# Moving the next-to-last output part into the last batch's scatter, with a shared PSUM tag and deferred adds

A Trainium2 kernel in Tile, reviewed for correctness before it was run.

## The reference

~~~python
import numpy as np
import jax
import jax.numpy as jnp
def _softmax(x, axis=-1):
    return jax.nn.softmax(x, axis=axis)
def _gelu(x):
    return jax.nn.gelu(x, approximate=True)
def _silu(x):
    return jax.nn.silu(x)
def _sigmoid(x):
    return jax.nn.sigmoid(x)
def _layernorm(x, axis=-1, eps=1e-05):
    m = jnp.mean(x, axis=axis, keepdims=True)
    v = jnp.var(x, axis=axis, keepdims=True)
    return (x - m) / jnp.sqrt(v + eps)
def _scatter_add(tgt, idx, src, axis=0):
    return tgt.at[idx].add(src)
def _segment_sum(src, seg, n):
    return jax.ops.segment_sum(src, seg, n)
kernel_name = 'mk_gnn_preln_d1_gnn_r8_49c34e'
def setup_inputs(seed: int=0):
    np.random.seed(seed)
    _w = jnp.asarray
    def _rec_inputs():
        import jax
        import jax.numpy as jnp
        _gk = jax.random.key(seed)
        x = -0.000202 + 1 * jax.random.normal(jax.random.fold_in(_gk, 1), (12500, 128), jnp.float32)
        _s = jax.random.randint(jax.random.fold_in(_gk, 2), (200000,), 0, 12500, jnp.int32)
        _d = jax.random.randint(jax.random.fold_in(_gk, 3), (200000,), 0, 12500, jnp.int32)
        _loop = jnp.arange(12500, dtype=jnp.int32)
        src = jnp.concatenate([_s, _d, _loop])
        dst = jnp.concatenate([_d, _s, _loop])
        _o = jnp.argsort(dst, stable=True)
        src = src[_o]
        dst = dst[_o]
        edge_attr_64 = 0.000155561 + 1.00019 * jax.random.normal(jax.random.fold_in(_gk, 11), (412500, 64), jnp.float32)
        return (x, src, dst, edge_attr_64)
    x, src, dst, edge_attr_64 = _rec_inputs()
    def _L0_gnn_setup():
        import jax, jax.numpy as jnp
        import numpy as np
        N_NODES, N_EDGES = (6250, 75000)
        NODE_DIM, EDGE_DIM = (128, 64)
        H, HD = (4, 32)
        key = jax.random.key(seed)
        k = jax.random.split(key, 6)
        node_features = jax.random.normal(k[0], (N_NODES, NODE_DIM), jnp.float32)
        edge_indices = jax.random.randint(k[1], (2, N_EDGES), 0, N_NODES, jnp.int32)
        edge_features = jax.random.normal(k[2], (N_EDGES, EDGE_DIM), jnp.float32)
        W_node = jax.random.normal(k[3], (H * HD, NODE_DIM), jnp.float32) / np.sqrt(NODE_DIM).astype(np.float32)
        W_edge = jax.random.normal(k[4], (H * HD, EDGE_DIM), jnp.float32) / np.sqrt(EDGE_DIM).astype(np.float32)
        a = jax.random.normal(k[5], (H, 3 * HD), jnp.float32)
        return {'node_features': node_features, 'edge_indices': edge_indices, 'edge_features': edge_features, 'W_node': W_node, 'W_edge': W_edge, 'a': a}
    _L0_gnn_all = _L0_gnn_setup()
    _L0_gnn_in = {k: v for k, v in _L0_gnn_all.items() if k in ('W_node', 'W_edge', 'a')}
    del _L0_gnn_all
    return {'x': x, 'src': src, 'dst': dst, 'edge_attr_64': edge_attr_64, 'L0_gnn_W_node': _L0_gnn_in['W_node'], 'L0_gnn_W_edge': _L0_gnn_in['W_edge'], 'L0_gnn_a': _L0_gnn_in['a']}
def reference(x, src, dst, edge_attr_64, L0_gnn_W_node, L0_gnn_W_edge, L0_gnn_a):
    import jax
    import jax.numpy as jnp
    def _L0_gnn_ref(node_features, edge_indices, edge_features, W_node, W_edge, a):
        import jax, jax.numpy as jnp
        import numpy as np
        N_NODES, N_EDGES = (6250, 75000)
        NODE_DIM, EDGE_DIM = (128, 64)
        H, HD = (4, 32)
        num_nodes = node_features.shape[0]
        num_edges = edge_indices.shape[1]
        h = (node_features @ W_node.T).reshape(num_nodes, H, HD)
        e = (edge_features @ W_edge.T).reshape(num_edges, H, HD)
        src, tgt = (edge_indices[0], edge_indices[1])
        h_src = h[src]
        h_tgt = h[tgt]
        att_in = jnp.concatenate([h_src, h_tgt, e], axis=-1)
        att = jnp.sum(att_in * a, axis=-1)
        att = jnp.where(att > 0, att, 0.2 * att)
        m = jnp.maximum(jax.ops.segment_max(att, tgt, num_segments=num_nodes), 0.0)
        ex = jnp.exp(att - m[tgt])
        ones = jnp.ones((num_edges,), node_features.dtype)
        deg = jax.ops.segment_sum(ones, tgt, num_segments=num_nodes)
        denom = jax.ops.segment_sum(ex, tgt, num_segments=num_nodes) + (num_edges - deg)[:, None] * jnp.exp(-m)
        w = ex / denom[tgt]
        h_prime = jax.ops.segment_sum(w[:, :, None] * h_src, tgt, num_segments=num_nodes)
        return h_prime.reshape(num_nodes, H * HD)
    edge_index = jnp.stack([src, dst])
    h = jnp.maximum(_layernorm(x, axis=-1), 0.0)
    x = x + _L0_gnn_ref(h, edge_index, edge_attr_64, L0_gnn_W_node, L0_gnn_W_edge, L0_gnn_a)
    return x
_drawn_inputs = setup_inputs
def setup_inputs(seed=0):
    import zlib
    import numpy as np
    out = dict(_drawn_inputs(seed))
    spreads = {}
    factors = {}
    for name, (base, spread) in spreads.items():
        noise = np.random.default_rng([zlib.crc32(name.encode()), seed]).standard_normal(out[name].shape)
        drawn = base * np.exp(spread * noise) if base else spread * noise
        out[name] = jnp.asarray(drawn.astype(out[name].dtype))
    for name, factor in factors.items():
        out[name] = (out[name] * factor).astype(out[name].dtype)
    return out
~~~

## The kernel before

This version passed the check below.

Parts that the change does not touch are left out, as marked.

~~~python
from contextlib import ExitStack
import concourse.bass as bass
import concourse.tile as tile
from concourse import mybir
from concourse.bass import ds
from concourse.masks import make_identity
from concourse._compat import with_exitstack
F32 = mybir.dt.float32
BF16 = mybir.dt.bfloat16
I32 = mybir.dt.int32
AF = mybir.ActivationFunctionType
OP = mybir.AluOpType
AX = mybir.AxisListType
ENG = mybir.EngineType
P = 128
N = 12500
D = 128
E = 412500
K = 64
H = 4
HD = D // H
T = 7
CE = T * P
CT = 2 * T
NCH = -(-E // CE)
LAST = -(-(E - (NCH - 1) * CE) // P)
SB = 4
CB = 2 * SB
NBT = -(-NCH // CB)
NSC = NBT * SB
NC2 = NSC * 2
COLS = NSC * CT
HALF = 4 * P
MB = 2
MC = MB * CB
W = 32
G = 3
NB = -(-N // P)
NQ = NB * (P // W)
GB = 7
XB = 9
XS = 3
R = CB * H
NQT = P // R
AW = HD + 3
HB = HD + 1
EROW = H * AW
ROW = EROW + H
BUF = max(CE, MC * 2 * AW, CB * H * AW)
BANKS = 2
BIG = 2.0**100
EPS = 1e-5
# ... lines 53 to 86 left out
):
    nc = tc.nc
    NG = -(-NC2 // P)
    const = ctx.enter_context(tc.tile_pool(name="const", bufs=1))
    dram = ctx.enter_context(tc.tile_pool(name="dram", bufs=1, space=bass.MemoryType.DRAM))
    table = dram.tile([NB * P, ROW], F32, name="table")
    pens = dram.tile([NC2, CE + 1], F32, name="pens")
    ident = const.tile([P, P], F32, name="ident")
    make_identity(nc, ident)
    rsame = const.tile([P, W], F32, name="rsame")
    tsel = const.tile([P, P // W], F32, name="tsel")
    riota = const.tile([P, W], F32, name="riota")
    nc.gpsimd.iota(riota, pattern=[[1, W]], base=0, channel_multiplier=0,
                   allow_small_or_imprecise_dtypes=True)
    eps = const.tile([P, 1], F32, name="eps")
    nc.gpsimd.memset(eps, EPS)
    rcol = const.tile([P, 1], F32, name="rcol")
    floor = const.tile([P, NC2], F32, name="floor")
    acc = const.tile([P, NQ, AW], F32, name="acc")
    lastm = const.tile([P, NC2, 2], F32, name="lastm")
    new = const.tile([P, NC2], F32, name="new")
    nid = const.tile([P, NC2 // 4], F32, name="nid")
    q0 = const.tile([1, NC2], I32, name="q0")
    least_i = const.tile([1, NC2], I32, name="least_i")
    wa3 = const.tile([P, SB, R], F32, name="wa3")
    ext = const.tile([P, NG, 2], F32, name="ext")
    base = const.tile([1, NC2], F32, name="base")
    bad = const.tile([1, NC2], F32, name="bad")
    left_row = const.tile([1, NSC], F32, name="left_row")
    down = const.tile([1, NSC], F32, name="down")
    nc.gpsimd.iota(down, pattern=[[-1, NSC]], base=NSC, channel_multiplier=0,
                   allow_small_or_imprecise_dtypes=True)
    total = const.tile([1, 1], I32, name="total")
    twb = const.tile([P, 2, 2, R], F32, name="twb")
    nc.gpsimd.memset(twb, 0.0)
    gate = const.tile([P, 1], F32, name="gate")
    sums = const.tile([W, 1], F32, name="sums")
    carry_m = const.tile([P, 1], F32, name="carry_m")
    nc.gpsimd.memset(carry_m, 0.0)
    carry = const.tile([P, AW - 1], F32, name="carry")
    nc.gpsimd.memset(carry, 0.0)
    indices = ctx.enter_context(tc.tile_pool(name="indices", bufs=3))
    def index(b):
        got = []
        for what, name in ((src, "src"), (dst, "dst")):
            t = indices.tile([P, SB * CT], I32, name=name)
            nc.sync.dma_start(t, what[:, b * SB * CT:(b + 1) * SB * CT])
            got.append(t)
        return got
    with (
        tc.manual_schedule(),
        tc.tile_pool(name="prep1", bufs=1) as p1,
        tc.tile_pool(name="prep2", bufs=2) as p2,
        tc.tile_pool(name="prep_ps", bufs=2, space=bass.MemoryType.PSUM) as pps,
    ):
        wn = p1.tile([P, D], F32, name="wn")
        nc.scalar.dma_start(wn, w_node)
        we = p1.tile([P, 2, K], F32, name="we")
        for s in range(2):
            nc.scalar.dma_start(we[:, s, :], w_edge)
        ac = p1.tile([P, 3], F32, name="ac")
        nc.scalar.dma_start(ac, a_col)
        first = p1.tile([P, 1], F32, name="first")
        nc.scalar.activation(first, eps, AF.Sqrt)
        pid = p1.tile([P, 1], I32, name="pid")
        nc.gpsimd.iota(pid, pattern=[[0, 1]], base=0, channel_multiplier=1)
        pr = p1.tile([P, 2], I32, name="pr")
        nc.vector.tensor_scalar(pr[:, 0:1], pid, W - 1, None, op0=OP.bitwise_and)
        nc.vector.tensor_scalar(pr[:, 1:2], pid, 5, None, op0=OP.arith_shift_right)
        prf = p1.tile([P, 2], F32, name="prf")
# ... lines 157 to 162 left out
        wall = p1.tile([P, ROW], F32, name="wall")
        nc.gpsimd.memset(wall, 0.0)
        rises, pens_sb = [], []
        def load_extents():
            for g in range(NG):
                n = min(P, NC2 - g * P)
                dch = p1.tile([P, CE], I32, name=f"dch{g}")
                nc.sync.dma_start(dch[:n, :], dstc[g * P:g * P + n, :])
                rise = p1.tile([P, CE - 1], I32, name=f"rise{g}")
                pen = p1.tile([P, CE + 1], F32, name=f"pen{g}")
                nc.gpsimd.memset(pen, -BIG)
                rises.append((dch, rise))
                pens_sb.append(pen)
        def extent(g):
            n = min(P, NC2 - g * P)
# ... lines 178 to 187 left out
        def load_rows(b0, n):
            full = min(n, (N - b0 * P) // P)
            s = Rows()
            s.b0, s.n = b0, n
            s.x = p2.tile([P, XB, D], F32, name="xg", bufs=5)
            nc.sync.dma_start(s.x[:, :full, :],
                              x[b0 * P:(b0 + full) * P, :].rearrange("(b p) d -> p b d", p=P))
            if full < n:
                nc.gpsimd.memset(s.x[:, full, :], 0.0)
                rest = N - (b0 + full) * P
                nc.sync.dma_start(s.x[:rest, full, :], x[(b0 + full) * P:N, :])
            s.stats = p2.tile([P, XB, 2, 3], F32, name="stats", bufs=5)
            s.units = []
            for i0 in range(0, n, XS):
                u = Rows()
                u.s, u.i0, u.m = s, i0, min(XS, n - i0)
                s.units.append(u)
            return s
        def measure(u):
            s = u.s
            for i in range(u.i0, u.i0 + u.m):
                nc.vector.bn_stats(s.stats[:, i, :, :].rearrange("p a b -> p (a b)"), s.x[:, i, :])
            if u is not s.units[-1]:
                return
            n = s.n
            tot = p2.tile([P, XB, 2], F32, name="tot", bufs=5)
            nc.vector.tensor_tensor(tot[:, :n, :], s.stats[:, :n, 0, 1:], s.stats[:, :n, 1, 1:], op=OP.add)
            dif = p2.tile([P, XB], F32, name="dif", bufs=5)
# ... lines 216 to 218 left out
            s.mean2, s.var = tot[:, :n, 0], dif[:, :n]
            measured.append(s)
        def root(s):
            n = s.n
            s.rstd = p2.tile([P, XB], F32, name="rstd", bufs=5)
            nc.scalar.activation(s.rstd[:, :n], s.var, AF.Sqrt, bias=eps, scale=1.0 / D)
            rooted.append(s)
        def deviate(s):
            n = s.n
            nc.vector.reciprocal(s.rstd[:, :n], s.rstd[:, :n])
            s.shift = p2.tile([P, XB], F32, name="shift", bufs=5)
            nc.vector.scalar_tensor_tensor(s.shift[:, :n], s.mean2, -0.5, s.rstd[:, :n], op0=OP.mult, op1=OP.mult)
        def normalize(u):
            s = u.s
            u.hn = p2.tile([P, XS, D], F32, name="hn", bufs=3)
            for i in range(u.m):
                k = slice(u.i0 + i, u.i0 + i + 1)
                if i == XS - 1 and u.i0 < 2 * XS:
                    nc.vector.tensor_scalar(u.hn[:, i, :], s.x[:, k, :].rearrange("p b d -> p (b d)"),
                                            s.rstd[:, k], s.shift[:, k], op0=OP.mult, op1=OP.add)
                else:
                    nc.scalar.activation(u.hn[:, i, :], s.x[:, k, :].rearrange("p b d -> p (b d)"), AF.Identity,
                                         scale=s.rstd[:, k], bias=s.shift[:, k])
        def turn(u):
            pt = pps.tile([P, XS, P], F32, name="pt")
# ... lines 244 to 246 left out
        def keep_turned(u):
            u.hT = p2.tile([P, XS, P], F32, name="hT", bufs=3)
            nc.vector.tensor_scalar(u.hT[:, :u.m, :], u.pt[:, :u.m, :], 0.0, None, op0=OP.max)
        def project(u):
            u.ph = pps.tile([P, XS, ROW], F32, name="ph")
            for i in range(u.m):
                nc.tensor.matmul(u.ph[:, i, :], u.hT[:, i, :], wall, start=True, stop=True)
        def keep_rows(u):
            s = u.s
            if u is s.units[0]:
                s.rows = p2.tile([P, XB, ROW], F32, name="rows")
            rows = s.rows[:, u.i0:u.i0 + u.m, :]
            nc.scalar.copy(rows, u.ph[:, :u.m, :])
            nc.gpsimd.memset(rows[:, :, :EROW].rearrange("p b (h k) -> p b h k", h=H)[:, :, :, HD:HD + 2], 1.0)
            return s if u is s.units[-1] else None
        def write(s):
            nc.scalar.dma_start(table[s.b0 * P:(s.b0 + s.n) * P, :].rearrange("(b p) c -> p b c", p=P),
                                s.rows[:, :s.n, :])
        starts = [sum(sizes[:i]) for i in range(len(sizes))]
        groups, units, measured, rooted = [], [], [], []
        def load_next():
            if len(groups) < len(sizes):
                s = load_rows(starts[len(groups)], sizes[len(groups)])
                groups.append(s)
                units.extend(s.units)
        for _ in range(5):
# ... lines 273 to 282 left out
        a_diag = p1.tile([P, 3, H], F32, name="a_diag")
        nc.vector.tensor_tensor(a_diag, ac[:, :, None].to_broadcast([P, 3, H]),
                                tsel[:, None, :].to_broadcast([P, 3, H]), op=OP.mult)
        pw = pps.tile([P, D], F32, name="pw", bufs=1)
        nc.tensor.transpose(pw, wn, ident)
        wall_h = wall[:, :EROW].rearrange("p (h k) -> p h k", h=H)
        nc.vector.tensor_copy(wall_h[:, :, :HD], pw.rearrange("p (h d) -> p h d", h=H))
        pa = pps.tile([P, 2 * H], F32, name="pw", bufs=1)
        nc.tensor.matmul(pa, wn, a_diag[:, 0:2, :].rearrange("p j h -> p (j h)"), start=True, stop=True)
        nc.vector.tensor_copy(wall_h[:, :, AW - 1], pa[:, :H])
        nc.vector.tensor_copy(wall[:, EROW:], pa[:, H:])
        full = None
        k = -2
        while k < len(units):
# ... lines 297 to 308 left out
            if k + 2 < len(units):
                turn(units[k + 2])
                u = units[k + 2]
                if u is u.s.units[-1]:
                    load_next()
            full = keep_rows(units[k]) if 0 <= k else None
            if k + ahead < len(units):
                measure(units[k + ahead])
# ... lines 317 to 324 left out
        pe = pps.tile([P, H], F32, name="pw", bufs=1)
        nc.tensor.matmul(pe, we.rearrange("p s k -> p (s k)"), a_diag[:, 2, :], start=True, stop=True)
        for s in range(2):
            for j in range(SB):
# ... lines 329 to 332 left out
        pb = [pps.tile([P, NC2], F32, name=f"pb{k}", bufs=1) for k in range(2)]
        for k in range(2):
            for g in range(NG):
                n = min(P, NC2 - g * P)
                nc.tensor.matmul(pb[k][:, g * P:g * P + n], ext[:n, g, k:k + 1].to_broadcast([n, P]),
                                 ident[:n, :n], start=True, stop=True)
        low = p1.tile([P, NC2], F32, name="low")
        nc.vector.tensor_copy(low, pb[0])
        top = p1.tile([P, NC2], F32, name="top")
        nc.vector.tensor_tensor_scan(top, low, low, 0.0, op0=OP.max, op1=OP.max)
        off = p1.tile([P, NC2], F32, name="off")
# ... lines 344 to 348 left out
        bi = p1.tile([P, NC2], I32, name="bi")
        nc.vector.tensor_copy(bi, top)
        nc.vector.tensor_copy(least_i, bi[0:1, :])
        bl = p1.tile([P, NC2], I32, name="bl")
        nc.vector.tensor_scalar(bl, bi, 5, None, op0=OP.arith_shift_right)
        nc.vector.tensor_copy(q0, bl[0:1, :])
        qn = p1.tile([P, NC2], F32, name="qn")
        nc.vector.tensor_copy(qn, bl)
        bm = p1.tile([P, NC2], F32, name="bm")
        nc.vector.tensor_scalar(bl, bi, W - 1, None, op0=OP.bitwise_and)
        nc.vector.tensor_copy(bm, bl)
        later = p1.tile([P, NC2], F32, name="later")
# ... lines 361 to 364 left out
        last = p1.tile([P, NC2], F32, name="last")
        nc.vector.memset(last, 1.0)
        nc.vector.tensor_copy(last[:, :NCH - 1], new[:, 1:NCH])
        nc.vector.tensor_scalar(new[:, 1:], new[:, 1:], -BIG, None, op0=OP.mult)
        nc.vector.tensor_tensor(lastm[:, :, 1], last, later, op=OP.mult)
# ... lines 370 to 375 left out
    work = stack.enter_context(tc.tile_pool(name="work", bufs=1))
    even = stack.enter_context(tc.tile_pool(name="even", bufs=1))
    ps = stack.enter_context(tc.tile_pool(name="ps", bufs=1, space=bass.MemoryType.PSUM))
    bank = ps.tile([P, T * R + W + GB * 4 + NC2 // 4], F32, name="exr")
    ex_ps = bank[:, :T * R].rearrange("p (t r) -> p t r", t=T)
    rows_ps = bank[:, T * R:T * R + W]
    em_ps = bank[:, T * R + W:T * R + W + GB * 4]
    nid_ps = bank[:, T * R + W + GB * 4:]
    nc.scalar.copy(rows_ps, riota)
    nc.scalar.copy(nid_ps, nid)
    hot = work.tile([P, T, CB, W], F32, name="hot")
    class Batch:
        pass
    def load(s):
        c0 = s.b * CB
        s.eft = work.tile([P, SB, CE], F32, name="eft")
        nc.sync.dma_start(s.eft, ef[s.b * SB:(s.b + 1) * SB, :, :].rearrange("j p e -> p j e"))
        s.mem = work.tile([P, 2, CE], F32, name="mem")
# ... lines 394 to 396 left out
        _, at = nc.values_load_multi_w_load_instructions(
            least_i[0:1, c0:c0 + CB], engines=[ENG.SP], min_val=0, max_val=NB * P - W,
            skip_runtime_bounds_check_because="a dst is at most N, and N + W at most NB * P")
        for i, v in enumerate(at):
            r = (i % 4) * W
            nc.sync.dma_start(twb[r:r + W, s.b % 2, i // 4, i * H:(i + 1) * H], table[ds(v, W), EROW:])
        s.hs = (work if s.b % 2 else even).tile([P, SB * CT, ROW], F32, name="hs")
        s.tiles = []
        for t in range(T):
            for sc in range(s.b * SB, (s.b + 1) * SB):
                held = tiles_of(sc) + [0, 0]
                for c in range(2):
                    i = (sc - s.b * SB) * CT + c * T + t
                    if t < held[c]:
                        s.tiles.append(i)
                    else:
                        nc.vector.memset(s.hs[:, i, :], 0.0)
    def gather(s, sums=None):
        if sums is not None:
            nc.gpsimd.tensor_copy(gate[:W, :], sums)
        for i in s.tiles:
# ... lines 418 to 420 left out
    def load_pen(s):
        s.pen = work.tile([R, CE + 1], F32, name="pen")
        rows = pens[s.b * CB:(s.b + 1) * CB, :]
        nc.sync.dma_start(s.pen, rows[:, None, :].to_broadcast([CB, H, CE + 1]))
    def begin(s):
        for k in range(2):
            pair = 2 * s.b + k
            nc.vector.tensor_tensor(s.mem[:, k, :], s.mem[:, k, :].bitcast(I32),
                                    nid_ps[:, pair:pair + 1].to_broadcast([P, CE]), op=OP.is_equal)
        s.z = ps.tile([R, CE], F32, name="z")
        for part in (slice(0, HALF), slice(HALF, CE)):
            for j in range(SB):
                nc.tensor.matmul(s.z[:, part], wa3[:, j, :], s.eft[:, j, part], start=(j == 0), stop=False)
        for part in (slice(0, HALF), slice(HALF, CE)):
            for k in range(2):
                nc.tensor.matmul(s.z[:, part], twb[:, s.b % 2, k, :], s.mem[:, k, part], start=False,
                                 stop=(k == 1))
        dk = work.tile([P, SB * CT], I32, name="dk")
        nc.vector.tensor_scalar(dk, s.dst, W - 1, None, op0=OP.bitwise_and)
        key = work.tile([P, SB * CT], F32, name="key")
        nc.vector.tensor_tensor(key.rearrange("p (c t) -> p c t", t=T), s.dst.rearrange("p (c t) -> p c t", t=T),
                                floor[:, s.b * CB:(s.b + 1) * CB, None].to_broadcast([P, CB, T]), op=OP.subtract)
        nc.vector.tensor_scalar(key, key, float(W), float(W), op0=OP.is_ge, op1=OP.mult)
        nc.vector.tensor_tensor(key, key, dk, op=OP.add)
        for q0 in range(0, s.chunks, 2):
            k = key[:, q0 * T:q0 * T + CT].rearrange("p (q t) -> p q t", t=T)
            nc.vector.tensor_tensor(hot[:, :, q0:q0 + 2, :].rearrange("p t q r -> p q t r"),
                                    rows_ps[:, None, None, :].to_broadcast([P, 2, T, W]),
                                    k[:, :, :, None].to_broadcast([P, 2, T, W]), op=OP.is_equal)
    def weigh(s):
        zst = work.tile([P, T, R], F32, name="zst")
        nc.vector.transpose(zst.rearrange("p t i -> p (t i)"),
                            s.hs[:, :, :EROW].rearrange("p (q t) (h k) -> p t q h k", t=T, h=H)[:, :, :, :, AW - 1])
        att = work.tile([P, BUF], F32, name="a")[:R, :CE]
# ... lines 455 to 460 left out
        up = ps.tile([P, BANKS * 512], F32, name="up")[:R, :CE]
        nc.vector.tensor_tensor_scan(up, s.pen[:, :CE], s.z, 0.0, op0=OP.add, op1=OP.max)
        m = work.tile([P, BUF], F32, name="m")[:R, :CE]
        nc.vector.tensor_tensor_scan(m[:, ::-1], s.pen[:, CE:0:-1], up[:, ::-1], 0.0, op0=OP.add, op1=OP.max)
        nc.vector.tensor_tensor(att, s.z, m, op=OP.subtract)
        both = work.tile([P, 2, T, R], F32, name="both")
        for g in range(NQT):
            nc.scalar.activation(both[g * R:(g + 1) * R, 0, :, :], grouped(att, g), AF.Exp)
        for g in range(NQT):
            nc.vector.scalar_tensor_tensor(both[g * R:(g + 1) * R, 1, :, :], grouped(s.pen[:, 1:], g), -1.0 / BIG,
                                           grouped(m, g), op0=OP.mult, op1=OP.mult)
        nc.vector.transpose(ex_ps.rearrange("p t r -> p (t r)"), both[:, 0, :, :].rearrange("p t r -> p (t r)"))
        nc.vector.transpose(s.hs[:, :, :EROW].rearrange("p (q t) (h k) -> p t q h k", t=T, h=H)[:, :, :, :, AW - 1],
                            both[:, 1, :, :].rearrange("p t r -> p (t r)"))
    def scatter(s):
        by_chunk = s.hs[:, :, :EROW].rearrange("p (q t) k -> p q t k", t=T)
        held = [n for j in range(SB) for n in tiles_of(s.b * SB + j)]
        step = G if s.b + 2 < NBT else 1
        for q0 in range(0, s.chunks, step):
            w = min(step, s.chunks - q0)
            for q in range(q0, q0 + w):
                n = held[q]
                rows = by_chunk[:, q, :n, :].rearrange("p t (h k) -> p t h k", h=H)[:, :, :, :HB]
                nc.vector.tensor_tensor(
                    rows, rows, ex_ps[:, :n, q * H:(q + 1) * H, None].to_broadcast([P, n, H, HB]), op=OP.mult)
            pa = ps.tile([P, G * H * AW], F32, name="pa", bufs=2)
            n = held[q0 + w - 1]
            order = [0, *range(n, T if w > 1 else n), *range(1, n)]
            for i in order:
                v = w if i < n else w - 1
                nc.tensor.matmul(pa[:v * W, :v * H * AW], hot[:, i, q0:q0 + v, :].rearrange("p q r -> p (q r)"), by_chunk[:, q0:q0 + v, i, :],
                                 start=(i == order[0]), stop=(i == order[-1]))
            collect(s, q0, w, pa)
    merged = {}
    def collect(s, q0, w, pa):
        first, last = merge_of(s.b)
        if s.b + 2 < NBT and q0 + w == s.chunks:
            nc.scalar.copy(sums, pa[:W, 0:1])
        if s.b == first and q0 == 0:
            n = chunks_of(first, last)
            r = work.tile([P, AW * (MC + 1)], F32, name="r")
            merged["r"] = r[:, :AW * (n + 1)].rearrange("p (d c) -> p d c", d=AW)
        for q in range(w):
            at = 1 + (s.b - first) * CB + q0 + q
            for h in range(H):
                to = merged["r"][h * W:(h + 1) * W, :, at]
                k = (q * H + h) * AW
                if s.b == NBT - 1 and q0 + w == s.chunks and h % 2:
                    nc.vector.tensor_copy(to, pa[q * W:(q + 1) * W, k:k + AW])
                else:
                    nc.scalar.copy(to, pa[q * W:(q + 1) * W, k:k + AW])
    def merge(c0, n):
        r = merged["r"]
        flat = (AW - 1) * (n + 1)
        f = ps.tile([P, BANKS * 512], F32, name="up")[:, :flat].rearrange("p (d c) -> p d c", d=AW - 1)
        nc.vector.memset(f[:, :, 0], 0.0)
        m = r[:, AW - 1, 1:n + 1]
        run = work.tile([P, MC + 1], F32, name="run")
        nc.vector.tensor_copy(run[:, 0:1], carry_m)
        mc = work.tile([P, MC], F32, name="mc")
# ... lines 521 to 524 left out
        dif = work.tile([P, 2, MC], F32, name="dif")
        nc.vector.tensor_tensor(dif[:, 0, :n], run[:, 0:n], run[:, 1:n + 1], op=OP.subtract)
        nc.vector.tensor_tensor(dif[:, 0, :n], dif[:, 0, :n], new[:, c0:c0 + n], op=OP.add)
        nc.vector.tensor_tensor(dif[:, 1, :n], m, run[:, 1:n + 1], op=OP.subtract)
        nc.scalar.activation(f[:, :HD + 1, 1:n + 1], dif[:, 0, None, :n].to_broadcast([P, HD + 1, n]), AF.Exp)
        scale = work.tile([P, MC], F32, name="scale")
        nc.scalar.activation(scale[:, :n], dif[:, 1, :n], AF.Exp)
        nc.vector.tensor_scalar(f[:, HD + 1, 1:n + 1], new[:, c0:c0 + n], 1.0 / BIG, 1.0, op0=OP.mult, op1=OP.add)
        nc.vector.tensor_copy(r[:, :AW - 1, 0], carry)
        part = r[:, :HD + 1, 1:n + 1]
        nc.vector.tensor_tensor(part, part, scale[:, None, :n].to_broadcast([P, HD + 1, n]), op=OP.mult)
        val = work.tile([P, CE], F32, name="up")[:, :flat].rearrange("p (d c) -> p d c", d=AW - 1)
        nc.vector.tensor_tensor_scan(val.rearrange("p d c -> p (d c)"), f.rearrange("p d c -> p (d c)"),
# ... lines 538 to 540 left out
        put = work.tile([P, BUF], F32, name="a")[:, :MC * 2 * AW].rearrange("p (c j d) -> p c j d", c=MC, j=2)
        here = ps.tile([P, MC, 2], F32, name="here")[:, :n, :]
# ... lines 543 to 545 left out
        for k in range(2):
            nc.vector.tensor_tensor(put[:, :n, k, :AW - 1], val[:, :, 1:n + 1].rearrange("p d c -> p c d"),
                                    here[:, :, k:k + 1].to_broadcast([P, n, AW - 1]), op=OP.mult)
        for i0 in range(0, n, CB):
            k = min(CB, n - i0)
            _, got = nc.values_load_multi_w_load_instructions(
                q0[0:1, c0 + i0:c0 + i0 + k], engines=[ENG.DVE], min_val=0, max_val=NQ - 2,
                skip_runtime_bounds_check_because="a dst is at most N, so its column is at most N // W")
            for i, v in enumerate(got):
                cols = acc[:, ds(v, 2), :]
                nc.vector.tensor_tensor(cols, cols, put[:, i0 + i, :, :], op=OP.add)
    def count_windows():
        nc.vector.memset(ext[:, :, 1], 0.0)
        for g in range(NG):
            n = min(P, NC2 - g * P)
            dch = work.tile([P, CE], I32, name="up")
            nc.sync.dma_start(dch[:n, :], dstc[g * P:g * P + n, :])
            nc.vector.tensor_reduce(ext[:n, g, 1:2], dch[:n, :], AX.X, OP.max)
        far = work.tile([P, NG], I32, name="far")
        nc.vector.tensor_tensor(far, ext[:, :, 1], ext[:, :, 0], op=OP.subtract)
        nc.vector.tensor_scalar(far, far, 5, None, op0=OP.arith_shift_right)
        more = work.tile([P, NG], F32, name="more")
        nc.vector.tensor_copy(more, far)
        row = ps.tile([1, NC2], F32, name="here")
        for g in range(NG):
            n = min(P, NC2 - g * P)
            nc.tensor.matmul(row[:, g * P:g * P + n], more[:n, g:g + 1], ident[:n, :n], start=True, stop=True)
        both = work.tile([1, NC2], F32, name="both")
        nc.vector.tensor_tensor(both, row, bad, op=OP.add)
        by_step = both.rearrange("p (s c) -> p s c", c=2)
        nc.vector.tensor_tensor(left_row, by_step[:, :, 0], by_step[:, :, 1], op=OP.max)
        sum_f = work.tile([1, 1], F32, name="sum_f")
        nc.vector.tensor_reduce(sum_f, left_row, AX.X, OP.add)
        need = work.tile([P, CE], F32, name="up")[0:1, :NC2]
        nc.vector.memset(need, 0.0)
        for b0, n, b in parts():
            c = (b + 1) * CB
            if c < NCH:
                nc.vector.memset(need[:, c:c + 1], float((b0 + n) * (P // W)))
        nc.vector.tensor_tensor(both, q0, need, op=OP.is_lt)
        more_f = work.tile([1, 1], F32, name="more_f")
        nc.vector.tensor_reduce(more_f, both, AX.X, OP.add)
        nc.vector.tensor_scalar(more_f, more_f, 1.0, None, op0=OP.min)
        nc.vector.tensor_tensor(total, more_f, sum_f, op=OP.max)
    def finish(pool, psum, tag, em, b0, n, by_act=False):
        q = slice(b0 * 4, (b0 + n) * 4)
        full = min(n, (N - b0 * P) // P)
        left = N - (b0 + full) * P
        xg = pool.tile([P, GB, D], F32, name="xg")
        nc.sync.dma_start(xg[:, :full, :], x[b0 * P:(b0 + full) * P, :].rearrange("(b p) d -> p b d", p=P))
        if full < n:
            nc.vector.memset(xg[:, full, :], 0.0)
            nc.sync.dma_start(xg[:left, full, :], x[(b0 + full) * P:N, :])
        em = em[:, :n * 4]
        nc.scalar.activation(em, acc[:, q, AW - 1], AF.Exp, scale=-1.0)
        rest = pool.tile([P, GB * 4], F32, name="rest")[:, :n * 4]
        nc.vector.tensor_scalar(rest, acc[:, q, HD + 1], -1.0, float(E), op0=OP.mult, op1=OP.add)
        nc.vector.tensor_tensor(em, em, rest, op=OP.mult)
        nc.vector.tensor_tensor(em, em, acc[:, q, HD], op=OP.add)
        nc.vector.reciprocal(em, em)
        wgt = pool.tile([P, BUF], F32, name="a")[:, :GB * 4 * HD].rearrange("p (q d) -> p q d", d=HD)
        nc.vector.tensor_tensor(wgt[:, :n * 4, :], acc[:, q, :HD], em[:, :, None].to_broadcast([P, n * 4, HD]),
                                op=OP.mult)
        w4 = wgt.rearrange("p (b s) d -> p b s d", s=4)
        po = psum.tile([P, 2, 512], F32, name=tag)[:, :, :2 * GB * HD].rearrange("p k (h b d) -> p k h b d", h=2, d=HD)
        for h in range(H):
            for s in range(4):
                if by_act:
                    nc.scalar.copy(po[s * W:(s + 1) * W, h // 2, h % 2, :n, :], w4[h * W:(h + 1) * W, :n, s, :])
                    continue
                nc.tensor.matmul(po[s * W:(s + 1) * W, h // 2, h % 2, :n, :],
                                 ident[:, h * W:(h + 1) * W], w4[:, :n, s, :], start=True, stop=True,
                                 tile_position=(0, s * W))
        for k in range(2):
            cols = xg[:, :n, k * 2 * HD:(k + 1) * 2 * HD].rearrange("p b (h d) -> p h b d", d=HD)
            nc.vector.tensor_tensor(cols, po[:, k, :, :n, :], cols, op=OP.add)
        def store():
            nc.sync.dma_start(out[b0 * P:(b0 + full) * P, :].rearrange("(b p) d -> p b d", p=P), xg[:, :full, :])
            if full < n:
                nc.sync.dma_start(out[(b0 + full) * P:N, :], xg[:left, full, :])
        return store
    batches = {}
    def batch(b):
        if b not in batches:
            s = batches[b] = Batch()
            s.b = b
            s.chunks = min(CB, NCH - b * CB)
        return batches[b]
    stores = []
    with tc.manual_schedule():
        for b in range(-1, NBT):
            if b == -1:
                for k in range(2):
                    batch(k).src, batch(k).dst = early[k]
                load_pen(batch(0))
            elif b + 2 < NBT:
                batch(b + 2).src, batch(b + 2).dst = index(b + 2)
            if b + 1 < NBT:
                load(batch(b + 1))
                gather(batch(b + 1), sums if b >= 1 else None)
            if b >= 0:
                s = batch(b)
                weigh(s)
                if b + 1 < NBT:
                    load_pen(batch(b + 1))
                for store in stores:
                    store()
                stores.clear()
                scatter(s)
            if b + 1 < NBT:
                begin(batch(b + 1))
            if b >= 0:
                first, last = merge_of(b)
                if b == last:
                    merge(first * CB, chunks_of(first, last))
                del batches[b]
            if b == 3:
                count_windows()
            for b0, n, behind in parts():
                if behind == b:
                    stores.append(finish(work, ps, "up", em_ps, b0, n, b + 2 < NBT))
        for store in stores:
            store()
    stack.close()
    stack = ctx.enter_context(ExitStack())
    work = stack.enter_context(tc.tile_pool(name="rest", bufs=1))
    ps = stack.enter_context(tc.tile_pool(name="rest_ps", bufs=1, space=bass.MemoryType.PSUM))
    def window():
        neg_big = work.tile([P, 1], F32, name="neg_big")
        nc.vector.memset(neg_big, -BIG)
        ones = work.tile([1, P], F32, name="ones")
        nc.vector.memset(ones, 1.0)
        rsum = work.tile([P, P // W, W], F32, name="rsum")
        nc.vector.tensor_copy(rsum, rsame[:, None, :].to_broadcast([P, P // W, W]))
        tn = work.tile([P, NB, H], F32, name="tn")
        nc.sync.dma_start(tn, table[:, EROW:].rearrange("(b p) h -> p b h", p=P))
        tq = work.tile([P, NQ], F32, name="tq")
        for s in range(P // W):
            ptn = ps.tile([P, NB], F32, name="pz")
            for h in range(H):
                nc.tensor.matmul(ptn[h * W:(h + 1) * W, :], ident[s * W:(s + 1) * W, s * W:(s + 1) * W],
                                 tn[s * W:(s + 1) * W, :, h], start=True, stop=True,
                                 tile_position=(s * W, h * W))
            nc.vector.tensor_copy(tq.rearrange("p (b s) -> p b s", s=P // W)[:, :, s], ptn)
        hit = work.tile([1, NSC], F32, name="hit")
        nc.vector.scalar_tensor_tensor(hit, left_row, 0.0, down, op0=OP.is_gt, op1=OP.mult)
        first = work.tile([1, 1], F32, name="first")
        nc.vector.tensor_reduce(first, hit, AX.X, OP.max)
        sel = work.tile([1, NSC], F32, name="sel")
        nc.vector.tensor_scalar(sel, down, first, None, op0=OP.is_equal)
        got = work.tile([1, 3], F32, name="got")
# ... lines 697 to 701 left out
        start = work.tile([1, 2], F32, name="start")
        nc.vector.scalar_tensor_tensor(start, got[:, 0:1].to_broadcast([1, 2]), float(W), got[:, 1:3],
                                       op0=OP.mult, op1=OP.add)
        none = work.tile([1, 1], F32, name="none")
        nc.vector.tensor_scalar(none, first, 0.0, 1e6, op0=OP.is_equal, op1=OP.mult)
        nc.vector.tensor_scalar(start, start, none, None, op0=OP.add)
        vals = work.tile([1, 3], I32, name="vals")
        nc.vector.tensor_scalar(first, first, -1.0, float(NSC), op0=OP.mult, op1=OP.add)
        nc.vector.tensor_scalar(vals[:, 0:1], first, float(NSC - 1), None, op0=OP.min)
        low = work.tile([1, 2], F32, name="low")
# ... lines 712 to 717 left out
        eft = work.tile([P, CE], F32, name="eft")
        nc.sync.dma_start(eft, ef[ds(sc, 1), :, :].rearrange("o p e -> p (o e)"))
        src_w = work.tile([P, CT], I32, name="src_w")
        nc.sync.dma_start(src_w, src.rearrange("p (s t) -> p s t", t=CT)[:, ds(sc, 1), :])
        dw = work.tile([P, CT], I32, name="dst_w")
        nc.sync.dma_start(dw, dst.rearrange("p (s t) -> p s t", t=CT)[:, ds(sc, 1), :])
        hs = work.tile([P, CT, ROW], F32, name="hs")
# ... lines 725 to 729 left out
        pst = ps.tile([P, 2], F32, name="pz")
        nc.tensor.matmul(pst, ones, start, start=True, stop=True)
        stc = work.tile([P, 2], F32, name="stc")
        nc.vector.tensor_copy(stc, pst)
        rel = work.tile([P, 2, T], F32, name="rel")
        nc.vector.tensor_tensor(rel, dw.rearrange("p (c t) -> p c t", c=2),
                                stc[:, :, None].to_broadcast([P, 2, T]), op=OP.subtract)
        far = work.tile([P, 2, T], F32, name="far")
# ... lines 738 to 741 left out
        key_w = work.tile([P, CT], F32, name="key_w")
        nc.vector.tensor_tensor(key_w, far.rearrange("p c t -> p (c t)"), dw, op=OP.add)
        sti = work.tile([P, 2], I32, name="sti")
        nc.vector.tensor_copy(sti, stc)
        nc.vector.tensor_scalar(sti, sti, W - 1, None, op0=OP.bitwise_and)
        rem = work.tile([P, 2], F32, name="rem")
        nc.vector.tensor_copy(rem, sti)
        mask = work.tile([P, 2, 2], F32, name="mask")
        nc.vector.tensor_scalar(mask[:, :, 0], rem, rcol, None, op0=OP.is_le)
        nc.vector.tensor_scalar(mask[:, :, 1], rem, rcol, None, op0=OP.is_gt)
        hmask = work.tile([P, 2, H, 2], F32, name="hmask")
        nc.vector.tensor_tensor(hmask, mask[:, :, None, :].to_broadcast([P, 2, H, 2]),
                                tsel[:, None, :, None].to_broadcast([P, 2, H, 2]), op=OP.mult)
        hot = work.tile([P, CT, W], F32, name="hot")
        nc.vector.tensor_tensor(hot, riota[:, None, :].to_broadcast([P, CT, W]),
                                key_w[:, :, None].to_broadcast([P, CT, W]), op=OP.is_equal)
        pen = work.tile([P, CT, W], F32, name="pen")
        nc.scalar.activation(pen, hot, AF.Identity, scale=BIG, bias=neg_big)
        pz = ps.tile([P, CE], F32, name="pz2")
        for part in (slice(0, HALF), slice(HALF, CE)):
            nc.tensor.matmul(pz[:W, part], wa3[:, 0, :], eft[:, part], start=True, stop=True)
        ze = work.tile([W, CE], F32, name="ze")
        nc.vector.tensor_copy(ze, pz[:W, :])
        pzt = ps.tile([P, T, W], F32, name="pz")
        for t in range(T):
            nc.tensor.transpose(pzt[:, t, :], ze[:, t * P:(t + 1) * P], ident[:W, :W])
        z = work.tile([P, CT, H], F32, name="z")
# ... lines 769 to 773 left out
        pt = ps.tile([P, 4, P], F32, name="pt")
# ... lines 775 to 777 left out
        hot_t = work.tile([P, 4, P], F32, name="hot_t")
        nc.scalar.copy(hot_t, pt)
        fade = work.tile([P, 2, 2], F32, name="fade")
        d = work.tile([P, 2, 2, H, 2], F32, name="d")
        for c in range(2):
            g = work.tile([P, T, H, W], F32, name="g")
# ... lines 784 to 786 left out
            pg = ps.tile([P, T * P], F32, name="pg")
            for i in range(T):
                nc.tensor.transpose(pg[:, i * P:(i + 1) * P], g[:, i, :, :].rearrange("p h r -> p (h r)"), ident)
            zmax = work.tile([P, 1], F32, name="zmax")
# ... lines 791 to 793 left out
            u = work.tile([P, 2], F32, name="u")
            nc.vector.scalar_tensor_tensor(u, tt, zmax, mask[:, c, :], op0=OP.add, op1=OP.mult)
            tm = work.tile([P, 2, 2], F32, name="tm")
# ... lines 797 to 803 left out
        dr = work.tile([P, 2, 2 * H], F32, name="dr")
        nc.vector.tensor_reduce(dr, d.rearrange("p c k h j -> p c (k h) j"), AX.X, OP.add)
        pe = ps.tile([P, CT + 2, 2 * H], F32, name="pe")
        ptm = pe[:, CT:, :]
        nc.tensor.matmul(ptm.rearrange("p c k -> p (c k)"), rsum.rearrange("p s r -> p (s r)"),
                         dr.rearrange("p c k -> p (c k)"), start=True, stop=True)
        bd = work.tile([P, 2, 4, 2 * H], F32, name="bd")
        nc.vector.tensor_tensor(bd, ptm[:, :, None, :].to_broadcast([P, 2, 4, 2 * H]),
                                tsel[:, None, :, None].to_broadcast([P, 2, 4, 2 * H]), op=OP.mult)
        for i, (c, f, w, u) in enumerate(groups):
            end = groups[i + 1][1] if i + 1 < len(groups) and groups[i + 1][0] == c else T
            nc.tensor.matmul(pe[:, c * T + f:c * T + end, :].rearrange("p t k -> p (t k)"),
                             hot_t[:w * W, i, :], bd[:w * W, c, :end - f, :].rearrange("p t k -> p (t k)"),
                             start=True, stop=True)
        att = work.tile([P, CT, H], F32, name="att")
        nc.vector.tensor_tensor(att, pe[:, :CT, :H], z, op=OP.add)
# ... lines 820 to 822 left out
        for c in range(2):
            nc.scalar.activation(hs4[:, c * T:(c + 1) * T, :, HD], att[:, c * T:(c + 1) * T, :], AF.Exp)
        pa = ps.tile([P, 2, H * AW], F32, name="pa")
        pas = work.tile([P, 2, H * AW], F32, name="pas")
        t2 = ps.tile([P, 2, AW], F32, name="pt")
        for c in range(2):
            t = slice(c * T, (c + 1) * T)
            nc.vector.tensor_tensor(hs4[:, t, :, :HD], hs4[:, t, :, :HD],
                                    hs4[:, t, :, HD:HD + 1].to_broadcast([P, T, H, HD]), op=OP.mult)
            for i in range(T):
                k = i % 4
# ... lines 834 to 837 left out
        for h in range(H):
            nc.tensor.matmul(t2[h * W:(h + 1) * W, :, :], rsame, pas[:, :, h * AW:(h + 1) * AW],
                             start=True, stop=True, tile_position=(0, h * W))
        for c in range(2):
            cols = acc[:, ds(q[c], 2), :AW - 1]
            t3 = work.tile([P, 2, AW - 1], F32, name="t3")
            nc.vector.tensor_tensor(t3, t2[:, c, None, :AW - 1].to_broadcast([P, 2, AW - 1]),
                                    mask[:, c, :, None].to_broadcast([P, 2, AW - 1]), op=OP.mult)
            old = cols[:, :, :HD + 1]
            nc.vector.tensor_tensor(old, old, fade[:, c, :, None].to_broadcast([P, 2, HD + 1]), op=OP.mult)
            nc.vector.tensor_tensor(cols, cols, t3, op=OP.add)
        rest = work.tile([1, 1], F32, name="left")
        nc.vector.tensor_reduce(rest, left_row, AX.X, OP.max)
        done = work.tile([1, 1], I32, name="done")
        nc.vector.tensor_scalar(done, rest, 0.0, None, op0=OP.is_le)
        rounds = nc.values_load(done[0:1, 0:1], min_val=0, max_val=1)
        with tc.For_i(0, rounds, 1):
            for b0 in range(0, NB, GB):
                finish(work, ps, "pg", ps.tile([P, GB * 4], F32, name="pz"), b0, min(GB, NB - b0))()
    windows = nc.values_load(total[0:1, 0:1], min_val=0, max_val=NCH * NQ)
    with tc.For_i(0, windows, 1):
        window()
def kernel(x, src, dst, edge_attr_64, L0_gnn_W_node, L0_gnn_W_edge, L0_gnn_a):
# ... lines 861 to 870 left out
    arrays = {
# ... lines 872 to 878 left out
        "a_col": np.ascontiguousarray(
            np.asarray(L0_gnn_a).reshape(H, 3, HD).transpose(0, 2, 1)).reshape(D, 3),
    }
    nc = bacc.Bacc("TRN2", target_bir_lowering=False, num_devices=1)
    args = [nc.dram_tensor(f"in_{k}", v.shape, mybir.dt.from_np(v.dtype), kind="ExternalInput").ap()
            for k, v in arrays.items()]
    args.append(nc.dram_tensor("out_0", (N, D), F32, kind="ExternalOutput").ap())
# ... lines 886 to 890 left out
~~~

## The change

The output part that becomes complete after the next-to-last batch is no longer finished ahead of the last batch's `weigh`. It is put off to the middle of that batch's `scatter`, where ScalarE copies move its weighted rows into PSUM. Its result goes into the `z` banks, which the last batch no longer needs, so `z` becomes a full two-bank tile. The VectorE add onto `x` is held back until just before the last chunk's matmuls, and the store goes out with the final ones.

~~~diff
--- before.py
+++ after.py
@@ -426,9 +426,9 @@
         for k in range(2):
             pair = 2 * s.b + k
             nc.vector.tensor_tensor(s.mem[:, k, :], s.mem[:, k, :].bitcast(I32),
                                     nid_ps[:, pair:pair + 1].to_broadcast([P, CE]), op=OP.is_equal)
-        s.z = ps.tile([R, CE], F32, name="z")
+        s.z = ps.tile([P, 1024], F32, name="z")[:R, :CE]
         for part in (slice(0, HALF), slice(HALF, CE)):
             for j in range(SB):
                 nc.tensor.matmul(s.z[:, part], wa3[:, j, :], s.eft[:, j, part], start=(j == 0), stop=False)
         for part in (slice(0, HALF), slice(HALF, CE)):
@@ -471,20 +471,27 @@
                                            grouped(m, g), op0=OP.mult, op1=OP.mult)
         nc.vector.transpose(ex_ps.rearrange("p t r -> p (t r)"), both[:, 0, :, :].rearrange("p t r -> p (t r)"))
         nc.vector.transpose(s.hs[:, :, :EROW].rearrange("p (q t) (h k) -> p t q h k", t=T, h=H)[:, :, :, :, AW - 1],
                             both[:, 1, :, :].rearrange("p t r -> p (t r)"))
+    LATE = (NCH - 1) % CB // 2
     def scatter(s):
         by_chunk = s.hs[:, :, :EROW].rearrange("p (q t) k -> p q t k", t=T)
         held = [n for j in range(SB) for n in tiles_of(s.b * SB + j)]
         step = G if s.b + 2 < NBT else 1
         for q0 in range(0, s.chunks, step):
             w = min(step, s.chunks - q0)
             for q in range(q0, q0 + w):
+                if s.b == NBT - 1 and q == LATE:
+                    for part in put_off:
+                        stores.append(finish(work, ps, "z", em_ps, *part, True, late))
                 n = held[q]
                 rows = by_chunk[:, q, :n, :].rearrange("p t (h k) -> p t h k", h=H)[:, :, :, :HB]
                 nc.vector.tensor_tensor(
                     rows, rows, ex_ps[:, :n, q * H:(q + 1) * H, None].to_broadcast([P, n, H, HB]), op=OP.mult)
             pa = ps.tile([P, G * H * AW], F32, name="pa", bufs=2)
+            if s.b == NBT - 1 and q0 + w == s.chunks:
+                for add in late:
+                    add()
             n = held[q0 + w - 1]
             order = [0, *range(n, T if w > 1 else n), *range(1, n)]
             for i in order:
                 v = w if i < n else w - 1
@@ -586,9 +593,9 @@
         more_f = work.tile([1, 1], F32, name="more_f")
         nc.vector.tensor_reduce(more_f, both, AX.X, OP.add)
         nc.vector.tensor_scalar(more_f, more_f, 1.0, None, op0=OP.min)
         nc.vector.tensor_tensor(total, more_f, sum_f, op=OP.max)
-    def finish(pool, psum, tag, em, b0, n, by_act=False):
+    def finish(pool, psum, tag, em, b0, n, by_act=False, late=None):
         q = slice(b0 * 4, (b0 + n) * 4)
         full = min(n, (N - b0 * P) // P)
         left = N - (b0 + full) * P
         xg = pool.tile([P, GB, D], F32, name="xg")
@@ -615,11 +622,16 @@
                     continue
                 nc.tensor.matmul(po[s * W:(s + 1) * W, h // 2, h % 2, :n, :],
                                  ident[:, h * W:(h + 1) * W], w4[:, :n, s, :], start=True, stop=True,
                                  tile_position=(0, s * W))
-        for k in range(2):
-            cols = xg[:, :n, k * 2 * HD:(k + 1) * 2 * HD].rearrange("p b (h d) -> p h b d", d=HD)
-            nc.vector.tensor_tensor(cols, po[:, k, :, :n, :], cols, op=OP.add)
+        def add():
+            for k in range(2):
+                cols = xg[:, :n, k * 2 * HD:(k + 1) * 2 * HD].rearrange("p b (h d) -> p h b d", d=HD)
+                nc.vector.tensor_tensor(cols, po[:, k, :, :n, :], cols, op=OP.add)
+        if late is None:
+            add()
+        else:
+            late.append(add)
         def store():
             nc.sync.dma_start(out[b0 * P:(b0 + full) * P, :].rearrange("(b p) d -> p b d", p=P), xg[:, :full, :])
             if full < n:
                 nc.sync.dma_start(out[(b0 + full) * P:N, :], xg[:left, full, :])
@@ -630,9 +642,9 @@
             s = batches[b] = Batch()
             s.b = b
             s.chunks = min(CB, NCH - b * CB)
         return batches[b]
-    stores = []
+    stores, put_off, late = [], [], []
     with tc.manual_schedule():
         for b in range(-1, NBT):
             if b == -1:
                 for k in range(2):
@@ -661,9 +673,11 @@
                 del batches[b]
             if b == 3:
                 count_windows()
             for b0, n, behind in parts():
-                if behind == b:
+                if behind == b == NBT - 2:
+                    put_off.append((b0, n))
+                elif behind == b:
                     stores.append(finish(work, ps, "up", em_ps, b0, n, b + 2 < NBT))
         for store in stores:
             store()
     stack.close()
~~~

## The check

The check is the build for the chip, then a run in the instruction-level simulator with its race detector on. The run must end, and the outputs must be finite and agree with the reference within bounds. The ways it can end:

A. it passes
B. a data race: two accesses to the same memory (SBUF, PSUM or DRAM) that nothing orders, a PSUM bank conflict among them
C. a semaphore race: a wait that different increments can meet, or an increment or clear that is not ordered with a wait and can change what the wait sees
D. deadlock or hang: instructions wait on each other for ever, whether the build finds the cycle, the simulator stops, or the run times out
E. NaN or inf turns up in an output or on the way
F. wrong values: finite, but they differ from the reference by more than the check allows
G. a read of memory that was never written or still holds another tile's data, or an access out of bounds
H. the build refuses the kernel: no space, an operand or instruction that the hardware rules do not allow, or a check of the builder such as low-precision accumulation
I. the chip stops the program with an error

## The review, before the run

**Constants.** NCH = 461 and NBT = 58. Batch 57 has 461 − 456 = 5 chunks, so `LATE` = 4 // 2 = 2. `step` is 1 there, so `q == LATE` fires once. `q0 + w == s.chunks` also fires once, at q0 = 4, after the part was started.

**PSUM space.** `exr` holds 400 fp32 (1 bank), `z` 2, `up` 2, `pa` 2×1 and `here` 1. That is 8 banks, as before. `[P, 1024]` matches the two banks that 896 columns already took, and the matmul halves 0:512 and 512:896 each stay in one bank.

**Tag `z`.** The last reader of batch 57's `s.z` is `nc.vector.tensor_tensor(att, s.z, m, ...)` in `weigh`, ahead of `scatter`. No `begin(58)` follows. One put-off part therefore gets the slot safely. Two would not fit at once, because the first `po` is held until `late` runs. The old code already needed at most one part per `behind`, since `xg` has one slot and stores are deferred.

**Tags `a` and `rest`.** `att` is consumed in `weigh`. `wgt` is read by the ScalarE copies inside `finish`, and `put` in `merge` comes later. These are safe.

**`em_ps` and `ex_ps`.** They share one tile and one bank. Accesses from ScalarE and VectorE are tracked on that tile and ordered by the framework.

**Values.** If a part is behind batch 56, its `acc` columns are complete after `merge` of 56, before scatter 57. The copies cover all four `s` and all four `h`, so `po` is fully written where `add` reads it. The closures and the positional call `*part, True, late` bind correctly.

**Tag `xg`: least trust.** `xg = pool.tile([P, GB, D], F32, name="xg")` comes from `work`, which has `bufs=1`. Its last reader is the DMA in `store()`.

- Before: the part behind 56 was finished at the end of trip 56. Its store went out in trip 57 after `weigh(s)`, through `for store in stores: store()`. The slot was free when the part behind 57 allocated its own `xg` at the end of trip 57.
- After: trip 57 flushes and clears `stores` before `scatter(s)`. `scatter` then appends the put-off part's store. Nothing flushes the list again inside that trip.
- At the end of trip 57, `elif behind == b` calls `finish(work, ps, "up", ...)` for the last part. Its first write is `nc.sync.dma_start(xg[:, :full, :], ...)` into the second `xg`.
- Only after the loop does `for store in stores: store()` issue the first part's store.

The second `xg` load needs the slot of the first `xg`. That slot is released only after all its accessors, including `nc.sync.dma_start(out[...], xg[...])`. That store is later in program order and on the same SP queue. `tc.manual_schedule()` encloses the whole loop and the final stores, so the code's order should stand. The load waits for the store, and the store sits behind the load. Deferring `add` is harmless, since it runs inside `scatter`. The deferred store closes the cycle.

**Do both parts exist?** A part behind 57 must exist, because the last nodes are complete only after chunk 460. `parts()` is not shown, so the part behind 56 is inferred. 456 chunks × about 27 nodes reach about block 96.8 of 98, so a cut there leaves a short tail, and the new branch tests for exactly that batch. If there were none, `put_off` would stay empty and the change would do nothing.

**Numerics.** ScalarE copies replace identity matmuls in fp32, and this path is already used by earlier parts. No concern.

The slot cycle should be found when the kernel is built. A second `xg` slot, or running the put-off store after `late` and before the last `finish`, would break it.

A 0.13, B 0.02, C 0.01, D 0.77, E 0.01, F 0.02, G 0.02, H 0.02, I 0.00

Forecast: D

## The result

The version deadlocked.

~~~text
DeadlockException: Deadlock detected!
Tile xg_22615 (needed by I-22616, InstDMACopy from kernel.py::602) is waiting for a slot of tag 'xg' (without tag= or offset=, a tile's tag is its name) of pool 'work' (bufs=1); all of that tag's slots are held by xg_22508.
If the tiles on a line above must be live at the same time, raise bufs= for their tag or give some of them another tag.
  line 900, in kernel: with tile.TileContext(nc) as tc:
~~~

## The repair

A later version passed the same check. Against the failing version:

~~~diff
--- before.py
+++ after.py
@@ -485,18 +485,21 @@
                         stores.append(finish(work, ps, "z", em_ps, *part, True, late))
                 n = held[q]
                 rows = by_chunk[:, q, :n, :].rearrange("p t (h k) -> p t h k", h=H)[:, :, :, :HB]
                 nc.vector.tensor_tensor(
                     rows, rows, ex_ps[:, :n, q * H:(q + 1) * H, None].to_broadcast([P, n, H, HB]), op=OP.mult)
             pa = ps.tile([P, G * H * AW], F32, name="pa", bufs=2)
             if s.b == NBT - 1 and q0 + w == s.chunks:
                 for add in late:
                     add()
+                for store in stores:
+                    store()
+                stores.clear()
             n = held[q0 + w - 1]
             order = [0, *range(n, T if w > 1 else n), *range(1, n)]
             for i in order:
                 v = w if i < n else w - 1
                 nc.tensor.matmul(pa[:v * W, :v * H * AW], hot[:, i, q0:q0 + v, :].rearrange("p q r -> p (q r)"), by_chunk[:, q0:q0 + v, i, :],
                                  start=(i == order[0]), stop=(i == order[-1]))
             collect(s, q0, w, pa)
     merged = {}
     def collect(s, q0, w, pa):
~~~

## Why

**The lines.** `finish` takes its tile with `xg = pool.tile([P, GB, D], F32, name="xg")`. Inside the batch loop the pool is `work`, opened with `bufs=1`, so only one `xg` can be live. Its last reader is `store()`, which is not run by `finish` but appended to `stores`. The change moves one call of `finish` past the only flush in the trip, and another `finish` follows before the next flush.

**Code order in the last trip.** NCH is 461 and NBT is 58, so the last trip is b = 57.

1. After `weigh(s)`, `for store in stores:` and `stores.clear()` empty the list.
2. `scatter(s)` reaches `q == LATE` and calls `finish(work, ps, "z", em_ps, *part, True, late)`. This writes the first `xg` and appends its store.
3. At the last chunk, `for add in late:` adds into that `xg`. The store is not issued.
4. After `merge`, the branch `elif behind == b:` calls `finish` for the final part. Its first write to a new `xg` is `nc.sync.dma_start(xg[:, :full, :], ...)`.
5. After the loop, the second `for store in stores:` issues both stores.

The holder, from step 2, precedes the waiter, from step 4. The holder's last reader comes only in step 5. The waiter needs the slot, the slot is released after the holder's store, and that store stands behind the waiter in code order and on the same SP queue.

The message matches this. It names tag `xg`, pool `work` and `bufs=1`, with `xg_22615` waiting and `xg_22508` holding. Counting from the hunk header `+593`, line 602 of the changed file is the `xg` load in `finish`, which is where the tool places the waiting DMA.

**Before the change.** The part behind b = 56 was finished at the end of that trip. Its store was issued in trip 57 after `weigh(s)`, before the final part took the slot.

**The repair.** It runs every pending store, then `stores.clear()`, right after the late adds at the last chunk. At that point the list holds only the put-off part's store. The store reads `xg` after `add()` has written it and precedes the final `finish`, so the slot can be released in time.

The `clear` is needed too. Without it the post-loop flush would issue the same store again, and the first `xg` would again have a reader behind the waiter (not run).

This is a cure. No check is relaxed, and the version that passed still stores the part once. The passing run also rules out two put-off parts, since their two `finish` calls would meet the same cycle with no store between them.

**Unrelated lines.** The `[P, 1024]` reshape of `z`, the ScalarE path and the choice of `LATE` do not cause the fault. Deferring `add` does not cause it either. It only fixes the earliest place where the store may go.

**Not settled.** That `tc.manual_schedule()` is what keeps the store from moving ahead of the load is inferred. The tool's hint of a second `xg` slot would cost 7 × 128 × 4 = 3584 bytes per partition. Whether it fits is not run.

## On a chip

The build stops with `DeadlockException`, so there is no program for a chip to run. If the same order were emitted with the slot wait in place, the SP queue would wait on a store behind it and the kernel would hang, the unsatisfiable set of waits that the Trainium skill lists under "Debugging Trainium Hangs". That second case rests on the code order and is not run.

## The review in hindsight

The review was right about the letter, the tile and the cycle. The deciding step was to list the trip in order: "trip 57 flushes and clears `stores` before `scatter(s)`. `scatter` then appends the put-off part's store. Nothing flushes the list again inside that trip." From there it needed only `bufs=1`, the last `finish` at the end of the trip, and `tc.manual_schedule()` holding the load and the store in code order on the SP queue.

It also compared this with the old order, where the store fell between the two `finish` calls. That comparison showed that the change had removed a release which the old code relied on.

Its second suggested fix, "running the put-off store after `late` and before the last `finish`", is what the repair does. Its claim that each `behind` has at most one part is borne out by the repaired version passing with one slot.

It took from `tc.manual_schedule()` that code order would stand. The result agrees with that but does not show it separately.

## What to carry to other kernels

When work that takes a single-buffered tile is moved later, move its deferred last reader with it. List, in code order, each first write of the tag, each last read and each flush of the deferred list; with one slot and under `tc.manual_schedule()`, every last read on the same engine as the next first write must fall before it. When a flush is added for a deferred list, clear the list as well, so that no second reader is issued later.
